# A change to a kernel

A Trainium2 kernel in raw Bass. Each change is traced through the code before it is run; then its result is given, and at the end why.

## The inputs

From the reference program:

~~~python
kernel_name = 'mk_sandwich_d1_jaxref_r8_d8c8e3'
~~~

The reference program's inputs, by name, type and shape:

~~~text
L0_attn_x: float32 [1, 2048, 128]
L0_attn_w_attn: float32 [384, 128]
L0_attn_w_proj: float32 [128, 128]
L0_ffn_Wqkv: float32 [6, 128, 3072]
L0_ffn_q_scale: float32 [6, 64]
L0_ffn_k_scale: float32 [6, 64]
L0_ffn_Wo: float32 [6, 1024, 128]
L0_ffn_ln_g: float32 [6, 128]
L0_ffn_ln_b: float32 [6, 128]
L0_ffn_W1: float32 [6, 128, 682]
L0_ffn_b1: float32 [6, 682]
L0_ffn_W2: float32 [6, 341, 128]
L0_ffn_b2: float32 [6, 128]
~~~

## The kernel

This version passes the check below. Parts that the changes do not touch are left out, as marked.

~~~python
from contextlib import ExitStack
import concourse.bass as bass
from concourse import mybir
F32 = mybir.dt.float32
BF16 = mybir.dt.bfloat16
ALU = mybir.AluOpType
ACT = mybir.ActivationFunctionType
AX = mybir.AxisListType
P = 128
WINDOW = 32
DIM_HEAD = 64
QK_SCALE = 8.0
# ... lines 13 to 16 left out
BANK = 512
PARTS = 3
HEADS1 = 16
def sandwich_kernel(nc, x_in, w_attn, w_proj, wqkv, q_scale, k_scale, wo, ln_g, ln_b, w1, b1, w2, b2,
                    rot_tables, halo_factor, window_mask, out):
    T, C = x_in.shape[1], x_in.shape[2]
    NT = T // P
    NCH = T // BANK
    DK = C // HEADS1
    DEPTH = wqkv.shape[0]
    INNER = wqkv.shape[2] // 3
# ... lines 28 to 30 left out
    NF = 3
# ... lines 32 to 50 left out
    with outer:
# ... lines 52 to 74 left out
        Y = sb("Y", [P, T + 1])
# ... lines 76 to 102 left out
        with ExitStack() as ctx:
# ... lines 104 to 110 left out
            turned = [ps(f"turned{b}", [P, BANK]) for b in range(2)]
# ... lines 112 to 115 left out
            proj_full, proj_free = sem1("proj_full"), sem1("proj_free")
# ... lines 117 to 214 left out
        with ExitStack() as ctx:
# ... lines 216 to 250 left out
            with nc.Block() as block:
# ... lines 252 to 298 left out
                def _(g):
# ... lines 300 to 304 left out
                    with loop(g, 0, HEADS1 // 2 - 1) as it:
                        for s in range(2):
                            h = it * 2 + s
                            g.wait_ge(pv_done, U * (h + 1))
                            g.tensor_copy(Vh[s][:, :, 0:DK],
                                          v_all[:, :, bass.ds((h + 2) * DK, DK)]).then_inc(vh_made, 1)
# ... lines 311 to 383 left out
                def _(pe):
# ... lines 385 to 417 left out
                    def values(h, s, u):
                        c, j = pv_units[u]
                        off = max(0, j - 4 * c) * P
                        pe.wait_ge(exp_done, h * U + (u + 1))
                        if j == 0 and (not isinstance(h, int) or NCH * h + c >= 2):
                            pe.wait_ge(o_free, NCH * h + (c - 1))
                        mm = pe.matmul(o_bank[c % 2][0:DK + 1, off:BANK], Vh[s][:, j, :], probs[u % 4][:, off:BANK],
                                       start=(j == 0), stop=(j == 4 * c + 3), skip_group_check=True)
                        mm.then_inc(pv_done, 1)
# ... lines 427 to 451 left out
        with ExitStack() as ctx:
# ... lines 453 to 465 left out
            with nc.Block() as block:
# ... lines 467 to 490 left out
                def _(a):
                    for n in range(NT // 4):
                        a.wait_ge(a_full, n + 1)
                        a.activation(att[:, 4 * n:4 * n + 4, :], banks[n % 2][:].rearrange("p (n c) -> p n c", n=4),
                                     ACT.Copy).then_inc(a_free, 1)
                    ln1[1](a)
                    ln2[1](a)
                    for n in range(NT // 4):
                        a.wait_ge(t_full, n + 1)
                        a.activation(Y[:, 1 + n * BANK:1 + (n + 1) * BANK], tbanks[n % 2][:],
                                     ACT.Copy).then_inc(t_free, 1)
# ... lines 502 to 518 left out
                                                ident[:])
                        last.then_inc(t_full, 1)
            clear_semaphores(ctx)
        with ExitStack() as ctx:
            sb, ps, sem2 = alloc(ctx)
            NCHK = INNER // BANK
# ... lines 525 to 531 stand in the diff
            wqkv_sb = sb("wqkv_sb", [P, 3 * INNER])
            wo_sb = sb("wo_sb", [P, PAIRS, P])
            w1_sb = sb("w1_sb", [P, 2 * FF])
            w2_sb = sb("w2_sb", [FW[0], NF, P])
            g_col, b_col, b2_col = sb("g_col", [P, 1]), sb("b_col", [P, 1]), sb("b2_col", [P, 1])
            b1_col = sb("b1_col", [FW[0], 2, NF])
# ... lines 538 to 543 left out
            xs = [sb(f"xs{s}", [P, P]) for s in range(2)]
            tab = [sb(f"tab{s}", [P, 4, DIM_HEAD]) for s in range(2)]
            squares = [sb(f"squares{m}", [P, HC, DIM_HEAD]) for m in range(QKC)]
            ssum = [sb(f"ssum{m}", [P, HC]) for m in range(QKC)]
            rnorm = [sb(f"rnorm{m}", [P, HC]) for m in range(QKC)]
            raw = [sb(f"raw{m}", [P, HC, DIM_HEAD]) for m in range(QKC)]
            qk_n = [sb(f"qk_n{m}", [P, HC, DIM_HEAD]) for m in range(QKC)]
            prod_c = [sb(f"prod_c{m}", [P, HC, DIM_HEAD]) for m in range(QKC)]
            prod_s = [sb(f"prod_s{m}", [P, HC, DIM_HEAD]) for m in range(QKC)]
# ... lines 553 to 572 left out
            pj = [ps(f"pj{b}", [P, BANK]) for b in range(2)]
# ... lines 574 to 581 left out
            wqk_loaded, wv_loaded, wo_loaded, ffn_loaded = (
                sem2(x) for x in ("wqk_loaded", "wv_loaded", "wo_loaded", "ffn_loaded"))
            shifted, tabled = sem2("shifted"), sem2("tabled")
            proj_full = per("wproj_full", 6)
            squared, copied, summed, clamped, rsqrted, normed = (
                per(x, QKC) for x in ("squared", "copied", "summed", "clamped", "rsqrted", "normed"))
            v_made = per("v_made", 2)
            cos_done, sin_done = per("cos_done", QKC), per("sin_done", QKC)
            turn_full, turn_taken = per("wturn_full", QKC), per("wturn_taken", QKC)
            halo_made, odd_made = sem2("halo_made"), sem2("odd_made")
            sc_full, sc_max, sc_taken, exped, den_made, rden_made, prob_made = (
                per(x, 2) for x in ("wsc_full", "sc_max", "sc_taken", "exped", "den_made", "rden_made", "prob_made"))
            pt_full, pt_taken = per("pt_full", 2), per("pt_taken", 2)
            pv_full, pv_taken = per("pv_full", 4), per("pv_taken", 4)
            wo_full, z_made = sem2("wo_full"), sem2("z_made")
            y_made = sem2("y_made")
            f_shifted, f_turned, f_stats, f_mv, f_eps, f_rstd, f_rows, f_back, f_xn = (
                sem2(x) for x in ("f_shifted", "f_turned", "f_stats", "f_mv", "f_eps", "f_rstd", "f_rows",
                                  "f_back", "f_xn"))
            gate_full, val_full, gated, hid_made = (per(x, NF) for x in ("gate_full", "val_full", "gated", "hid_made"))
            f_out = sem2("f_out")
# ... lines 603 to 613 stand in the diff
            }
            def start_ahead(eng, name):
                for q in ahead[name]:
                    eng.sem_inc(q, COUNT0)
            def done(n):
                return n + 1
            def odd_done(n):
                return 32 * (n + 1)
            def chunk_done(f):
                return f + 1 + NCH
            SLOTS = BANK // P
            ALL = ("qk", "turn", "attend", "out", "ffn")
            def run_slots(eng, chunk):
                everything = [ALL] * SLOTS
                chunk(0, 0, [ALL[:k + 1] for k in range(SLOTS)])
                with loop(eng, 0, DEPTH - 1) as l:
                    with loop(eng, 1, NCH) as c:
                        chunk(l, c, everything)
                    chunk(l + 1, 0, everything)
                with loop(eng, 1, NCH) as c:
# ... lines 634 to 637 left out
            def layer_start(c):
                return isinstance(c, int) and c == 0
            def tile_at(c, k):
                return (NT + k if k < 0 else k) if layer_start(c) else c * SLOTS + k
            def ffn_chunk(l, c):
                return l * NCH + c + (COUNT0 - 1), (NCH - 1 if layer_start(c) else c - 1)
            def ffn_layers(l, c):
                return l if layer_start(c) else l + 1
# ... lines 646 to 652 left out
            with nc.Block() as block:
                @block.sync
                def _(sp):
                    sp.sem_inc(odd_made, 32 * COUNT0)
# ... lines 657 to 662 left out
                    def shift_values(n, s):
                        sp.wait_ge(v_made[0], done(n))
                        sp.wait_ge(v_made[1], done(n))
                        sp.dma_start(v_odd[s][WINDOW:P, :], v_even[s][0:P - WINDOW, :]).then_inc(odd_made, 16)
                        sp.dma_start(v_odd[s][0:WINDOW, :], v_even[1 - s][P - WINDOW:P, :]).then_inc(odd_made, 16)
                    def load_projection(l, m, loaded):
                        sp.wait_ge(consts_loaded, 16 * CONSTS)
                        sp.wait_ge(proj_full[m], l * NT + COUNT0)
                        cols = slice(m * BANK, (m + 1) * BANK)
                        sp.dma_start(wqkv_sb[:, cols],
                                     wqkv[bass.ds(l, 1), :, cols].rearrange("a c n -> (a c) n")).then_inc(loaded, 16)
                    def load_out_weights(l):
                        sp.wait_ge(consts_loaded, 16 * CONSTS)
                        sp.wait_ge(wo_full, l * NT + COUNT0)
                        sp.dma_start(wo_sb[:], wo[bass.ds(l, 1), :, :].rearrange("a (n p) c -> p (a n) c", p=P)
                                     ).then_inc(wo_loaded, 16)
                    def load_ffn(l):
                        sp.wait_ge(consts_loaded, 16 * CONSTS)
                        sp.wait_ge(y_made, l * NCH + (NCH + COUNT0))
                        wl = bass.ds(l, 1)
                        for dst, src in ((g_col, ln_g), (b_col, ln_b), (b2_col, b2)):
                            sp.dma_start(dst[:], src[wl, :].rearrange("a p -> p a")).then_inc(ffn_loaded, 16)
                        for k in range(2):
                            for j in range(NF):
                                sp.dma_start(b1_col[0:FW[j], k, j:j + 1],
                                             b1[wl, k * FF + FO[j]:k * FF + FO[j] + FW[j]].rearrange("a p -> p a")
                                             ).then_inc(ffn_loaded, 16)
                        sp.dma_start(w1_sb[:], w1[wl, :, :].rearrange("a c n -> (a c) n")).then_inc(ffn_loaded, 16)
                        for j in range(NF):
                            sp.dma_start(w2_sb[0:FW[j], j, :],
                                         w2[wl, FO[j]:FO[j] + FW[j], :].rearrange("a c n -> (a c) n")
                                         ).then_inc(ffn_loaded, 16)
# ... lines 695 to 715 left out
                def _(g):
# ... lines 717 to 721 left out
                    def make_table(n, l, i, s):
                        g.wait_ge(consts_loaded, 16 * CONSTS)
                        g.wait_ge(cos_done[QKC - 1], done(n - 2))
                        g.wait_ge(sin_done[QKC - 1], done(n - 2))
                        scales = qk_scales[:, bass.ds(l, 1), :, :].rearrange("p a k d -> p (a k) d")
                        g.tensor_tensor(tab[s][:], rot[:, bass.ds(i, 1), :, :].rearrange("p a k d -> p (a k) d"),
                                        scales, ALU.mult).then_inc(tabled, 1)
                    def power(n, m):
                        g.wait_ge(clamped[m], done(n))
                        g.wait_ge(normed[m], done(n - 1))
                        g.tensor_tensor(rnorm[m][:], ssum[m][:], minus_half[:, 0:HC], ALU.pow).then_inc(rsqrted[m], 1)
                    def sines(n, m, s):
                        g.wait_ge(normed[m], done(n))
                        g.wait_ge(tabled, done(n))
                        g.wait_ge(turn_full[m], done(n - 1))
                        sine_product(g, m, s)
                    def ffn_power(f):
                        g.wait_ge(f_eps, done(f))
                        g.tensor_tensor(frstd[:], frstd[:], minus_half[:, 0:4], ALU.pow).then_inc(f_rstd, 1)
                    def chunk(l, c, slots):
                        f, _ = ffn_chunk(l, c)
                        for k, stages in enumerate(slots):
# ... lines 744 to 760 stand in the diff
                def _(v):
                    start_ahead(v, "vector")
                    v.sem_inc(y_made, COUNT0 + NCH)
# ... lines 764 to 775 stand in the diff
                        v.wait_ge(summed[m], done(n))
                        v.tensor_scalar(ssum[m][:], ssum[m][:], NORM_EPS ** 2, None, ALU.max).then_inc(clamped[m], 1)
                    def rotate(n, m, s):
                        v.wait_ge(copied[m], done(n))
                        v.wait_ge(rsqrted[m], done(n))
                        v.wait_ge(sin_done[m], done(n - 1))
                        v.tensor_tensor(qk_n[m][:], raw[m][:], rnorm[m][:].unsqueeze(2).broadcast_to([P, HC, DIM_HEAD]),
                                        ALU.mult).then_inc(normed[m], 1)
                        v.wait_ge(normed[m], done(n))
                        v.wait_ge(turn_full[m], done(n - 1))
                        v.wait_ge(tabled, done(n))
                        k = 2 * (m // NCHK)
                        v.tensor_tensor(prod_c[m][:], qk_n[m][:],
                                        tab[s][:, k, :].unsqueeze(1).broadcast_to([P, HC, DIM_HEAD]),
                                        ALU.mult).then_inc(cos_done[m], 1)
                        if m not in SIN_ON_GPSIMD:
                            sine_product(v, m, s)
                    def halo(n, s):
                        for m in range(NCHK, QKC):
                            v.wait_ge(turn_taken[m], done(n - 1))
# ... lines 796 to 798 left out
                    def soft_in(n, b):
                        v.wait_ge(sc_full[b], done(n))
                        src = sb_[b][:].rearrange("p (g k) -> p g k", g=G)
                        v.tensor_reduce(smax[b][:], src, AX.X, ALU.max).then_inc(sc_max[b], 1)
                        v.wait_ge(sc_max[b], done(n))
                        v.wait_ge(prob_made[b], done(n - 1))
                        v.tensor_tensor(ssx[b][:], src, smax[b][:].unsqueeze(2).broadcast_to([P, G, 2 * WINDOW]),
                                        ALU.subtract).then_inc(sc_taken[b], 1)
                    def soft_out(n, b):
                        v.wait_ge(exped[b], done(n))
                        v.tensor_reduce(den[b][:], ssx[b][:], AX.X, ALU.add).then_inc(den_made[b], 1)
                        v.wait_ge(den_made[b], done(n))
                        v.reciprocal(rden[b][:], den[b][:]).then_inc(rden_made[b], 1)
                        v.wait_ge(rden_made[b], done(n))
                        v.wait_ge(pt_full[b], done(n - 1))
                        v.tensor_tensor(probs[b][:], ssx[b][:],
                                        rden[b][:].unsqueeze(2).broadcast_to([P, G, 2 * WINDOW]),
                                        ALU.mult).then_inc(prob_made[b], 1)
                    def add_stream(n, i):
                        v.wait_ge(wo_full, done(n))
                        v.tensor_tensor(Z[:, bass.ds(i * P + 1, P)], ub[0][:, 0:P], Y[:, bass.ds(i * P + 1, P)],
                                        ALU.add).then_inc(z_made, 1)
# ... lines 821 to 832 left out
                    def ffn_rows(f):
                        v.wait_ge(f_rstd, done(f))
                        for k in range(4):
                            last = v.tensor_scalar(xr[:, k, :], tb[0][:, k * P:(k + 1) * P], mv[:, k, 0:1],
                                                   frstd[:, k:k + 1], ALU.subtract, ALU.mult)
                        last.then_inc(f_rows, 1)
                    def hidden(f, j):
                        v.wait_ge(val_full[j], done(f))
                        v.wait_ge(gated[j], done(f))
                        v.wait_ge(f_out, done(f - 1))
                        v.scalar_tensor_tensor(out=hid[j][0:FW[j], :], in0=pj[1][0:FW[j], :],
                                               scalar=b1_col[0:FW[j], 0, j:j + 1], in1=gate[j][0:FW[j], :],
                                               op0=ALU.add, op1=ALU.mult).then_inc(hid_made[j], 1)
                    def add_ffn(f, place):
                        v.wait_ge(f_out, done(f))
                        cols = bass.ds(place * BANK + 1, BANK)
                        v.scalar_tensor_tensor(out=Y[:, cols], in0=tb[0][:], scalar=b2_col[:, 0:1], in1=Z[:, cols],
                                               op0=ALU.add, op1=ALU.add).then_inc(y_made, 1)
                    def chunk(l, c, slots):
                        f, place = ffn_chunk(l, c)
                        for k, stages in enumerate(slots):
# ... lines 854 to 903 stand in the diff
                        a.activation(squares[m][:], pj[m % 2][:].rearrange("p (h d) -> p h d", h=HC),
                                     ACT.Square).then_inc(squared[m], 1)
                        a.wait_ge(normed[m], done(n - 1))
                        a.activation(raw[m][:], pj[m % 2][:].rearrange("p (h d) -> p h d", h=HC),
                                     ACT.Copy).then_inc(copied[m], 1)
                    def take_v(n, k, s):
                        a.wait_ge(proj_full[QKC + k], done(n))
                        a.wait_ge(pv_full[3], done(n - 2))
                        a.wait_ge(odd_made, odd_done(n - 1))
                        a.activation(v_even[s][:, k * BANK:(k + 1) * BANK], pj[k][:], ACT.Copy).then_inc(v_made[k], 1)
                    def take_q(n, m):
                        a.wait_ge(turn_full[m], done(n))
                        a.wait_ge(sc_full[1], done(n - 1))
                        for h in range(2):
                            rows = slice(h * half, (h + 1) * half)
                            last = a.activation(qbd[rows, m * PC:(m + 1) * PC, :, h, :],
                                                tb[m % 2][rows, :].rearrange("p (a w q) -> p a w q", a=PC, w=NW), ACT.Copy)
                        last.then_inc(turn_taken[m], 1)
                    def take_k(n, m, s):
                        a.wait_ge(turn_full[m], done(n))
                        a.wait_ge(halo_made, done(n - 1))
                        a.wait_ge(sc_full[1], done(n - 2))
                        k = m - NCHK
                        a.activation(kt[s][:, k * PC:(k + 1) * PC, WINDOW:KW],
                                     tb[m % 2][:].rearrange("p (a t) -> p a t", a=PC), ACT.Copy).then_inc(turn_taken[m], 1)
                    def exps(n, b):
                        a.wait_ge(sc_taken[b], done(n))
                        a.activation(ssx[b][:], ssx[b][:], ACT.Exp, scale=QK_SCALE).then_inc(exped[b], 1)
                    def take_pt(n, b):
                        a.wait_ge(pt_full[b], done(n))
                        a.wait_ge(pv_full[3], done(n - 1))
                        for w in range(2):
                            rows = slice(w * half, (w + 1) * half)
                            last = a.activation(ptbd[rows, b * PC:(b + 1) * PC, :, w, :],
                                                ub[b][rows, :].rearrange("p (a g q) -> p a g q", a=PC, g=2), ACT.Copy)
                        last.then_inc(pt_taken[b], 1)
                    def take_o(n, u):
                        a.wait_ge(pv_full[u], done(n))
                        a.wait_ge(wo_full, done(n - 1))
                        for h in range(2):
                            rows = slice(h * half, (h + 1) * half)
                            src = ub[u % 2][rows, :].rearrange("p (aw h q) -> p aw h q", h=2, q=2 * WINDOW)[:, :, h, :]
                            last = a.activation(ot[rows, 2 * u:2 * u + 2, :].rearrange("p a (w q) -> p (a w) q", w=2),
                                                src, ACT.Copy)
                        last.then_inc(pv_taken[u], 1)
                    def ffn_shift(n, f, place):
                        a.wait_ge(z_made, done(n))
                        a.wait_ge(f_turned, done(f - 1))
                        a.activation(sx[0:half, :], Z[0:half, bass.ds(place * BANK + 1, BANK)], ACT.Copy)
                        a.activation(sx[half:P, :], Z[half:P, bass.ds(place * BANK, BANK)],
                                     ACT.Copy).then_inc(f_shifted, 1)
                    def ffn_scale(f):
                        a.wait_ge(f_back, done(f))
                        a.wait_ge(val_full[NF - 1], done(f - 1))
                        a.activation(xn[:], tb[1][:], ACT.Identity, bias=b_col[:, 0:1],
                                     scale=g_col[:, 0:1]).then_inc(f_xn, 1)
                    def gelu(f, j):
                        a.wait_ge(gate_full[j], done(f))
                        a.wait_ge(hid_made[j], done(f - 1))
                        a.activation(gate[j][0:FW[j], :], pj[0][0:FW[j], :], ACT.Gelu,
                                     bias=b1_col[0:FW[j], 1, j:j + 1]).then_inc(gated[j], 1)
                    def chunk(l, c, slots):
                        f, place = ffn_chunk(l, c)
                        for k, stages in enumerate(slots):
# ... lines 968 to 1034 stand in the diff
                        pe.wait_ge(sin_done[m], done(n))
                        if m < 2:
                            pe.wait_ge(turn_taken[m + 2], done(n - 1))
                            if out_f is not None and m == 0:
                                pe.wait_ge(y_made, chunk_done(out_f))
                            if norm_f is not None and m == 1:
                                pe.wait_ge(f_xn, done(norm_f))
                        else:
                            pe.wait_ge(turn_taken[m - 2], done(n))
# ... lines 1044 to 1049 left out
                    def scores(n, first, b, s):
                        pe.wait_ge(sc_taken[b], done(n - 1))
                        for m in (b, b + 2):
                            pe.wait_ge(turn_taken[m], done(n))
# ... lines 1054 to 1068 left out
                    def turn_probs(n, b):
# ... lines 1070 to 1072 left out
                        else:
                            pe.wait_ge(pv_taken[3], done(n - 1))
# ... lines 1075 to 1078 left out
                    def values(n, u, s):
                        pe.wait_ge(pt_taken[u // 2], done(n))
                        if u < 2:
                            pe.wait_ge(pt_taken[u], done(n))
                            if u == 0:
                                pe.wait_ge(odd_made, odd_done(n))
                                pe.wait_ge(v_made[1], done(n))
                        else:
                            pe.wait_ge(pv_taken[u - 2], done(n))
# ... lines 1088 to 1097 left out
                    def project_out(n):
                        pe.wait_ge(pv_taken[2], done(n))
                        pe.wait_ge(pv_taken[3], done(n))
                        for pair in range(PAIRS):
                            last = pe.matmul(ub[0][:, 0:P], wo_sb[:, pair, :], ot[:, pair, :], start=(pair == 0),
                                             stop=(pair == PAIRS - 1))
                        last.then_inc(wo_full, 1)
                    def ffn_turn(n, f, turned):
                        pe.wait_ge(f_shifted, done(f))
                        if turned:
                            pe.wait_ge(turn_taken[2], done(n))
# ... lines 1109 to 1131 stand in the diff
                            col = (FF if k == 0 else 0) + FO[j]
                            pe.matmul(pj[k][0:FW[j], :], w1_sb[:, col:col + FW[j]], xn[:], start=True,
                                      stop=True).then_inc(full[j], 1)
                    def ffn_out(f):
                        for j in range(NF):
                            pe.wait_ge(hid_made[j], done(f))
                        for j in range(NF):
                            last = pe.matmul(tb[0][:], w2_sb[0:FW[j], j, :], hid[j][0:FW[j], :], start=(j == 0),
                                             stop=(j == NF - 1))
                        last.then_inc(f_out, 1)
                    def chunk(l, c, slots):
                        f, _ = ffn_chunk(l, c)
                        for k, stages in enumerate(slots):
# ... lines 1145 to 1195 stand in the diff
                    run_slots(pe, chunk)
            clear_semaphores(ctx)
        with ExitStack() as ctx:
            sb, ps, sem1 = alloc(ctx)
            tbanks = [ps(f"fbank{b}", [P, BANK]) for b in range(2)]
            rows = sb("rows", [P, NT, P])
            t_full, t_free, out_made, stored = sem1("l_full"), sem1("l_free"), sem1("out_made"), sem1("stored")
            ln3 = norm_steps("ln3", yrow, rows, sb("ln_sq3", [P, NT, P]))
            with nc.Block() as block:
                @block.tensor
                def _(pe):
                    for n in range(NT // 4):
                        if n >= 2:
                            pe.wait_ge(t_free, n - 1)
                        for j in range(4):
                            t = 4 * n + j
                            last = pe.transpose(tbanks[n % 2][:, j * P:(j + 1) * P], Y[:, 1 + t * P:1 + (t + 1) * P], ident[:])
                        last.then_inc(t_full, 1)
                @block.scalar
                def _(a):
                    for n in range(NT // 4):
                        a.wait_ge(t_full, n + 1)
                        a.activation(yrow[:, 4 * n:4 * n + 4, :], tbanks[n % 2][:].rearrange("p (n c) -> p n c", n=4),
                                     ACT.Copy).then_inc(t_free, 1)
# ... lines 1220 to 1234 left out
def shape_constants(T):
    import numpy as np
    half = np.arange(0, DIM_HEAD, 2, dtype=np.float32)
# ... lines 1238 to 1241 left out
    power = (np.arange(T) % P - P // 2) / (WINDOW // 2)
# ... lines 1243 to 1251 left out
    hidden = (key < q) | (key > q + WINDOW) | np.zeros((1, 2, 1), bool)
    before = (p[:, None, None] < P // 2) & (np.arange(2)[None, :, None] == 0) & (key < WINDOW)
# ... lines 1254 to 1275 left out
~~~

## The check

Each version is built for the chip and then run in the instruction-level simulator with its race detector on. The run must end, and the outputs must be finite and agree with the reference within bounds. A version can fail by a data race, a semaphore race, a deadlock, NaN or inf, wrong values, a read of memory that it has not written, or a refusal by the build. The simulator fills memory that was never written with NaN and refuses most reads of bytes that still belong to an earlier tile.

## Change 1, to the kernel above

~~~diff
--- before.py
+++ after.py
@@ -525,7 +525,7 @@
             HC = BANK // DIM_HEAD
             PC = PAIRS // NCHK
             QKC = 2 * NCHK
-            SIN_ON_GPSIMD = (2, 3)
+            SIN_ON_GPSIMD = ()
             CONSTS = 7
             FFN_LOADS = 4 + 3 * NF
             KW = WINDOW + P
@@ -603,11 +603,11 @@
             COUNT0 = 2
             ahead = {
                 "gpsimd": (tabled, *rsqrted, *[sin_done[m] for m in SIN_ON_GPSIMD], f_rstd),
-                "vector": (shifted, *summed, *clamped, *normed, *cos_done,
+                "vector": (*summed, *clamped, *normed, *cos_done,
                            *[sin_done[m] for m in range(QKC) if m not in SIN_ON_GPSIMD], halo_made, *sc_max,
                            *sc_taken, *den_made, *rden_made, *prob_made, z_made, f_stats, f_mv, f_eps, f_rows,
                            *hid_made),
-                "scalar": (*squared, *copied, *v_made, *turn_taken, *exped, *pt_taken, *pv_taken,
+                "scalar": (shifted, *squared, *copied, *v_made, *turn_taken, *exped, *pt_taken, *pv_taken,
                            f_shifted, f_xn, *gated),
                 "tensor": (*proj_full, *turn_full, *sc_full, *pt_full, *pv_full, wo_full,
                            f_turned, f_back, *gate_full, *val_full, f_out),
@@ -744,17 +744,17 @@
                             n, s = count_of(l, c, k), k % 2
                             if "turn" in stages:
                                 for m in SIN_ON_GPSIMD:
-                                    if m != 0:
-                                        sines(n - 1, m, 1 - s)
+                                    sines(n - 1, m, 1 - s)
                             if "qk" in stages:
                                 make_table(n, l, tile_at(c, k), s)
+                            if "qk" in stages:
+                                power(n, 0)
+                                power(n, 1)
                             if "ffn" in stages and k == 2:
                                 ffn_power(f)
                             if "qk" in stages:
-                                for m in range(QKC):
-                                    power(n, m)
-                                    if m == 1 and 0 in SIN_ON_GPSIMD:
-                                        sines(n, 0, s)
+                                power(n, 2)
+                                power(n, 3)
                     g.wait_ge(consts_loaded, 16 * CONSTS)
                     run_slots(g, chunk)
                 @block.vector
@@ -764,12 +764,6 @@
                     v.memset(Z[:, 0:1], 0.0)
                     v.wait_ge(consts_loaded, 16 * CONSTS)
                     v.tensor_copy(wmask[:], wmask_f[:]).then_inc(mask_made, 1)
-                    half = P // 2
-                    def shift_tile(n, l, c, i, s):
-                        v.wait_ge(y_made, l * NCH + c + (COUNT0 + 1))
-                        v.wait_ge(proj_full[5], done(n - 2))
-                        v.tensor_copy(xs[s][0:half, :], Y[0:half, bass.ds(i * P + 1, P)])
-                        v.tensor_copy(xs[s][half:P, :], Y[half:P, bass.ds(i * P, P)]).then_inc(shifted, 1)
                     def sums(n, m):
                         v.wait_ge(squared[m], done(n))
                         v.tensor_reduce(ssum[m][:], squares[m][:], AX.X, ALU.add).then_inc(summed[m], 1)
@@ -854,50 +848,51 @@
                             n, s = count_of(l, c, k), k % 2
                             qk, turn, attend = (x in stages for x in ALL[:3])
                             norm, mlp = ("ffn" in stages and k == x for x in (2, 3))
-                            if turn:
-                                rotate(n - 1, 1, 1 - s)
                             if attend:
                                 soft_in(n - 2, 0)
+                                soft_in(n - 2, 1)
+                                soft_out(n - 2, 0)
                             if turn:
                                 rotate(n - 1, 2, 1 - s)
-                            if attend:
-                                soft_in(n - 2, 1)
-                                soft_out(n - 2, 0)
+                            if "out" in stages:
+                                add_stream(n - 3, tile_at(c, k - 3))
                             if turn:
                                 rotate(n - 1, 3, 1 - s)
                             if attend:
                                 soft_out(n - 2, 1)
-                            if "out" in stages:
-                                add_stream(n - 3, tile_at(c, k - 3))
+                            if qk:
+                                sums(n, 0)
+                                sums(n, 1)
+                            if mlp:
+                                v.wait_ge(ffn_loaded, 16 * FFN_LOADS * ffn_layers(l, c))
+                                hidden(f, 0)
                             if turn:
                                 halo(n - 1, 1 - s)
-                            if qk:
-                                shift_tile(n, l, c, tile_at(c, k), s)
                             if norm:
                                 ffn_stats(f)
                             if mlp:
-                                v.wait_ge(ffn_loaded, 16 * FFN_LOADS * ffn_layers(l, c))
-                                hidden(f, 0)
-                            if norm and not qk:
-                                ffn_rows(f)
-                            if qk:
-                                sums(n, 0)
-                                if norm:
-                                    ffn_rows(f)
-                                sums(n, 1)
-                            if mlp:
                                 hidden(f, 1)
                             if qk:
+                                rotate(n, 0, s)
+                            if norm:
+                                ffn_rows(f)
+                            if mlp:
+                                hidden(f, 2)
+                            if qk:
                                 sums(n, 2)
-                                rotate(n, 0, s)
+                                rotate(n, 1, s)
                                 sums(n, 3)
                             if mlp:
-                                hidden(f, 2)
                                 add_ffn(f, place)
                     run_slots(v, chunk)
                 @block.scalar
                 def _(a):
                     half = P // 2
+                    def shift_tile(n, l, c, i, s):
+                        a.wait_ge(y_made, l * NCH + c + (COUNT0 + 1))
+                        a.wait_ge(proj_full[5], done(n - 2))
+                        a.activation(xs[s][0:half, :], Y[0:half, bass.ds(i * P + 1, P)], ACT.Copy)
+                        a.activation(xs[s][half:P, :], Y[half:P, bass.ds(i * P, P)], ACT.Copy).then_inc(shifted, 1)
                     def take_qk(n, m):
                         a.wait_ge(proj_full[m], done(n))
                         a.wait_ge(summed[m], done(n - 1))
@@ -968,67 +963,84 @@
                             n, s = count_of(l, c, k), k % 2
                             qk, turn, attend = (x in stages for x in ALL[:3])
                             norm, mlp = ("ffn" in stages and k == x for x in (2, 3))
+                            if qk:
+                                shift_tile(n, l, c, tile_at(c, k), s)
                             if attend:
                                 exps(n - 2, 0)
+                            if qk:
+                                take_qk(n, 0)
+                            if attend:
                                 exps(n - 2, 1)
+                            if qk:
+                                take_qk(n, 1)
+                            if mlp:
+                                a.wait_ge(ffn_loaded, 16 * FFN_LOADS * ffn_layers(l, c))
+                                ffn_scale(f)
+                                if turn:
+                                    take_v(n - 1, 0, 1 - s)
+                                    take_v(n - 1, 1, 1 - s)
+                                    take_q(n - 1, 0)
+                                    take_q(n - 1, 1)
+                                gelu(f, 0)
+                                if turn:
+                                    take_k(n - 1, 2, 1 - s)
+                                    take_k(n - 1, 3, 1 - s)
+                                if attend:
+                                    take_pt(n - 2, 0)
+                                    take_pt(n - 2, 1)
+                                gelu(f, 1)
+                                if attend:
+                                    take_o(n - 2, 0)
+                                    take_o(n - 2, 1)
+                                gelu(f, 2)
+                                if attend:
+                                    take_o(n - 2, 2)
+                                    take_o(n - 2, 3)
+                                if qk:
+                                    take_qk(n, 2)
+                                    take_qk(n, 3)
+                                continue
                             if turn:
                                 take_q(n - 1, 0)
                                 take_q(n - 1, 1)
-                                take_k(n - 1, 2, 1 - s)
-                                take_k(n - 1, 3, 1 - s)
+                                take_v(n - 1, 0, 1 - s)
+                                take_v(n - 1, 1, 1 - s)
                             if norm:
                                 ffn_shift(n - 3, f, place)
                             if turn:
-                                take_v(n - 1, 0, 1 - s)
-                                take_v(n - 1, 1, 1 - s)
-                            if mlp:
-                                gelu(f, 0)
+                                take_k(n - 1, 2, 1 - s)
+                                take_k(n - 1, 3, 1 - s)
                             if attend:
                                 take_pt(n - 2, 0)
                                 take_pt(n - 2, 1)
                             if qk:
-                                take_qk(n, 0)
-                                take_qk(n, 1)
+                                take_qk(n, 2)
                             if attend:
                                 take_o(n - 2, 0)
                                 take_o(n - 2, 1)
-                            if mlp:
-                                gelu(f, 1)
                             if qk:
-                                take_qk(n, 2)
                                 take_qk(n, 3)
-                            if mlp:
-                                gelu(f, 2)
                             if attend:
                                 take_o(n - 2, 2)
                                 take_o(n - 2, 3)
-                            if norm:
-                                a.wait_ge(ffn_loaded, 16 * FFN_LOADS * ffn_layers(l, c))
-                                ffn_scale(f)
                     start_ahead(a, "scalar")
                     a.wait_ge(inits, 4)
                     run_slots(a, chunk)
                 @block.tensor
                 def _(pe):
-                    def project_qk(n, m, s, mlp_f):
+                    def project(n, m, s, ffn_f=None, alone=False):
                         if m == 0:
                             pe.wait_ge(shifted, done(n))
+                        if ffn_f is not None and m % 2 == 0:
+                            pe.wait_ge(gated[NF - 1], done(ffn_f))
+                            pe.wait_ge(hid_made[NF - 1], done(ffn_f))
                         if m < 2:
-                            pe.wait_ge(v_made[m], done(n - 1))
+                            pe.wait_ge(copied[m + 2], done(n - 1))
+                        elif m < QKC:
+                            pe.wait_ge(*((copied[m - 2], done(n)) if alone else (v_made[m - 2], done(n - 1))))
                         else:
-                            pe.wait_ge(copied[m - 2], done(n))
-                        if mlp_f is not None and m % 2 == 0:
-                            pe.wait_ge(gated[m // 2], done(mlp_f))
-                            pe.wait_ge(hid_made[m // 2], done(mlp_f))
+                            pe.wait_ge(*((copied[m - 2], done(n)) if alone else (copied[m - QKC], done(n + 1))))
                         pe.matmul(pj[m % 2][:], xs[s][:], wqkv_sb[:, m * BANK:(m + 1) * BANK], start=True,
-                                  stop=True).then_inc(proj_full[m], 1)
-                    def project_v(n, k, s, after_f):
-                        if after_f is not None and k == 0:
-                            pe.wait_ge(gated[NF - 1], done(after_f))
-                            pe.wait_ge(hid_made[NF - 1], done(after_f))
-                        pe.wait_ge(copied[2 + k], done(n))
-                        m = QKC + k
-                        pe.matmul(pj[k][:], xs[s][:], wqkv_sb[:, m * BANK:(m + 1) * BANK], start=True,
                                   stop=True).then_inc(proj_full[m], 1)
                     def turn_qk(n, m, out_f, norm_f):
                         pe.wait_ge(cos_done[m], done(n))
@@ -1109,23 +1121,17 @@
                         for k in range(4):
                             last = pe.transpose(tb[0][:, k * P:(k + 1) * P], sx[:, k * P:(k + 1) * P], ident[:])
                         last.then_inc(f_turned, 1)
-                    def ffn_turn_back(n, f, turned):
+                    def ffn_turn_back(f):
                         pe.wait_ge(f_rows, done(f))
-                        if turned:
-                            pe.wait_ge(turn_taken[3], done(n))
                         for k in range(4):
                             last = pe.transpose(tb[1][:, k * P:(k + 1) * P], xr[:, k, :], ident[:])
                         last.then_inc(f_back, 1)
-                    def feature(n, f, j, stages):
+                    def feature(n, f, j, turned):
                         if j == 0:
                             pe.wait_ge(f_xn, done(f))
-                        if j == 0 and "turn" in stages:
-                            pe.wait_ge(v_made[0], done(n - 1))
-                            pe.wait_ge(v_made[1], done(n - 1))
-                        elif j > 0 and "qk" in stages:
-                            pe.wait_ge(copied[2 * j - 2], done(n))
-                            pe.wait_ge(copied[2 * j - 1], done(n))
-                        elif j > 0:
+                            for q in v_made:
+                                pe.wait_ge(q, done(n - 1 if turned else n - 4))
+                        else:
                             pe.wait_ge(gated[j - 1], done(f))
                             pe.wait_ge(hid_made[j - 1], done(f))
                         for k, full in ((0, gate_full), (1, val_full)):
@@ -1145,51 +1151,68 @@
                             n, s = count_of(l, c, k), k % 2
                             qk, turn, attend = (x in stages for x in ALL[:3])
                             norm, mlp = ("ffn" in stages and k == x for x in (2, 3))
+                            after = f - 1 if k == 0 else None
                             if attend:
                                 scores(n - 2, layer_start(c) and k == 2, 0, s)
                                 scores(n - 2, layer_start(c) and k == 2, 1, s)
+                            if mlp:
+                                ffn_turn_back(f)
+                            if qk:
+                                if k == 0 and layer_start(c):
+                                    pe.wait_ge(wqk_loaded, (l + 1) * (16 * QKC))
+                                project(n, 0, s)
+                                project(n, 1, s)
                             if "out" in stages:
                                 if k == 3 and layer_start(c):
                                     pe.wait_ge(wo_loaded, (l + 1) * 16)
                                 project_out(n - 3)
+                            if mlp:
+                                pe.wait_ge(ffn_loaded, 16 * FFN_LOADS * ffn_layers(l, c))
+                                if turn:
+                                    project(n - 1, 4, 1 - s)
+                                    project(n - 1, 5, 1 - s)
+                                    turn_qk(n - 1, 0, None, f)
+                                    turn_qk(n - 1, 1, None, f)
+                                feature(n, f, 0, turn)
+                                if turn:
+                                    turn_qk(n - 1, 2, None, f)
+                                    turn_qk(n - 1, 3, None, f)
+                                if attend:
+                                    turn_probs(n - 2, 0)
+                                    turn_probs(n - 2, 1)
+                                feature(n, f, 1, turn)
+                                if attend:
+                                    values(n - 2, 0, s)
+                                    values(n - 2, 1, s)
+                                feature(n, f, 2, turn)
+                                if attend:
+                                    values(n - 2, 2, s)
+                                    values(n - 2, 3, s)
+                                if qk:
+                                    project(n, 2, s, f)
+                                    project(n, 3, s, f)
+                                ffn_out(f)
+                                continue
                             if turn:
-                                after = f - 1 if k == 0 else None
-                                for m in range(QKC):
-                                    turn_qk(n - 1, m, after, f if mlp else None)
+                                turn_qk(n - 1, 0, after, None)
+                                turn_qk(n - 1, 1, after, None)
                                 if k == 1 and layer_start(c):
                                     pe.wait_ge(wv_loaded, (l + 1) * (16 * 2))
-                                project_v(n - 1, 0, 1 - s, after)
-                                project_v(n - 1, 1, 1 - s, after)
-                            if norm:
-                                ffn_turn(n - 1, f, turn)
-                            if mlp:
-                                pe.wait_ge(ffn_loaded, 16 * FFN_LOADS * ffn_layers(l, c))
-                                feature(n, f, 0, stages)
+                                project(n - 1, 4, 1 - s, None, not qk)
+                                project(n - 1, 5, 1 - s, None, not qk)
+                                turn_qk(n - 1, 2, after, None)
+                                turn_qk(n - 1, 3, after, None)
                             if attend:
                                 turn_probs(n - 2, 0)
                                 turn_probs(n - 2, 1)
+                            if norm:
+                                ffn_turn(n - 1, f, turn)
                             if qk:
-                                if k == 0 and layer_start(c):
-                                    pe.wait_ge(wqk_loaded, (l + 1) * (16 * QKC))
-                                project_qk(n, 0, s, f if mlp else None)
-                                project_qk(n, 1, s, f if mlp else None)
+                                project(n, 2, s, None, not turn)
+                                project(n, 3, s, None, not turn)
                             if attend:
-                                values(n - 2, 0, s)
-                                values(n - 2, 1, s)
-                            if mlp:
-                                feature(n, f, 1, stages)
-                            if qk:
-                                project_qk(n, 2, s, f if mlp else None)
-                                project_qk(n, 3, s, f if mlp else None)
-                            if mlp:
-                                feature(n, f, 2, stages)
-                            if attend:
-                                values(n - 2, 2, s)
-                                values(n - 2, 3, s)
-                            if norm:
-                                ffn_turn_back(n - 1, f, turn)
-                            if mlp:
-                                ffn_out(f)
+                                for u in range(4):
+                                    values(n - 2, u, s)
                     start_ahead(pe, "tensor")
                     pe.wait_ge(mask_made, 1)
                     pe.wait_ge(inits, 4)
~~~

### Trace

1. The diff, in order.
 - `SIN_ON_GPSIMD = ()`: all four sine products are now on the vector engine.
 - `ahead`: `shifted` moves from the vector list to the scalar list.
 - gpsimd chunk: `power` is split around `ffn_power`; `sines` becomes dead.
 - vector: `shift_tile` is removed; the chunk is reordered. `rotate(n,1)` now runs in the same slot as `rotate(n,0)`, and `rotate(2)`, `rotate(3)` run one slot later.
 - scalar: `shift_tile` is added as two ACT copies into `xs[s]`; the chunk gets an `mlp` branch ending in `continue`.
 - tensor: `project` replaces `project_qk` and `project_v` (banks `pj[0]`, `pj[1]`); `ffn_turn_back` loses its `turn_taken[3]` wait; `feature` has new waits; the chunk is reordered, with `ffn_turn` late in slot 2.

2. Semaphore owners. With `SIN_ON_GPSIMD` empty, `ahead["vector"]` holds all four `sin_done`, and vector alone increments them. `shifted` is preset and incremented by scalar alone. Each semaphore keeps one incrementing engine, so this closes.

3. `xs` operands. `Y[half:P, bass.ds(i * P, P)]` starts at partition 64, as the vector copy did, and ACT reads and writes SBUF. Column `i*P` can belong to the previous chunk. At layer start c=0, column 0 is the pad. `y_made` is on a single vector queue and counts cumulatively, so the wait covers earlier chunks. The first half has no increment of its own, but ACT is strict FIFO and the second copy carries it. The reuse wait `proj_full[5]` at done(n-2) covers the reader of `xs[s]`. Is m=5 still the last projection of tile n-2? Its tile's m=4,5 are issued a slot later than its m=0..3. Yes.

4. `pj` banks in a regular slot (k=0,1,2). PE issues P0(n), P1(n), P4(n-1), P5(n-1), P2(n), P3(n).
 - P0(n) waits `copied[2]` at done(n-1), the previous occupant of `pj[0]`.
 - P4(n-1) has m=4, alone false, and waits `copied[0]` at done((n-1)+1)=done(n). The occupant is P0(n), so this matches.
 - P2(n) waits `v_made[0]` at done(n-1), matching P4(n-1).
 `take_qk` does Square and Copy on one queue, so `copied` covers both reads.

5. `pj` banks in slot k=3 (mlp). P0, P1, P4(n-1), P5(n-1), then features, then P2(n), P3(n) with `ffn_f=f`.
 - Feature 0 waits both `v_made` at done(n-1). Features 1 and 2 wait `gated[j-1]` and `hid_made[j-1]`.
 - P2 has m%2==0, so it waits `gated[2]` and `hid_made[2]`. P3 follows it in PE order, so both banks are free.
 - The next slot's P0 waits `copied[2]` of that tile. This closes.

6. Edge slots. The first chunk begins with qk only.
 - k=0 prologue: P0, P1, then P2, P3 with alone=`not turn`=True, waiting `copied[0]` at done(n). This is right.
 - First slots of a later layer: does a pipeline with all stages mix layers? `run_slots` uses `everything` for `chunk(l + 1, 0, ...)`, so slot 0 handles tile n of the new layer and tile n-1 of the old one. P4(n-1) at k=0 then uses old V weights; the new ones are awaited at k==1 before `project(n-1,4)`. This keeps the old position. `load_projection` gates on `proj_full[m]`.
 - Drain, turn without qk: project(n-1,4) with alone=True waits `copied[2]` at done(n-1), the occupant P2(n-1). This is right.
 - A drain mlp slot without turn: feature 0 waits `v_made` at done(n-4). Drain slot indices are in left-out lines, but the last tile is plausibly N-1 and mlp comes at n=N+3, so n-4=N-1. This is consistent.

7. First chunk, slot 3: `chunk(0,0,[ALL[:k+1]...])` gives k=3 the stages qk, turn, attend, out, and no ffn, so P2(n) has no `ffn_f` and `not turn` is False. P2 waits `v_made` at done(n-1). Fine.

8. FFN across slots 2 and 3. In slot 2 PE issues `ffn_turn(n-1, f, turn)` after turns 2 and 3 and `turn_probs`. It writes `tb[0]` and waits `turn_taken[2]` at done(n-1), the last reader of `tb[0]`. `ffn_shift` waits `z_made` at done(n-3); vector's `add_stream` in slot 2 runs after `rotate(n-1,2)`.
 Then `ffn_stats` and `ffn_rows` (vector, slot 2) read `tb[0]`. `ffn_turn_back(f)` in slot 3 writes `tb[1]`; the previous occupant is turn 3 of tile n-2 (slot-3 numbering), read by `take_k(n-1,3)` of slot 2. Does something cover it? PE in slot 3 first runs `scores(n-2, …)`, which waits `turn_taken[m]` for m in (b, b+2) at done(n-2). That includes `turn_taken[3]` of exactly that tile. This is the line that closes the removed wait. In the drain without attend, an earlier slot's scores cover it: the last tile's scores come one slot after its turns.

9. `tb` in slot 3. `turn_qk(n-1,0,None,f)` must write `tb[0]` after `ffn_rows` has read it. `ffn_turn_back` waited `f_rows` earlier on PE. `turn_qk(…,1,…)` waits `f_xn`, the reader of `tb[1]`. Then `ffn_out` writes `tb[0]` after turn 2 of tile n-1. Its reader is `take_k(n-1,2)`. Is there a wait before `ffn_out`? `ffn_out` itself waits only `hid_made[0..2]`. Before it, `hid_made[2]` follows `gated[2]`, from `gelu(f,2)`, which scalar issues after `take_k(n-1,2)` on its strict FIFO. The chain is therefore take_k → gelu(f,2) `gated[2]` → hidden(f,2) → `hid_made[2]` → PE. The order is real and carried by completion. It closes.
 The next slot's `turn_qk(m=0)` waits `y_made` at `chunk_done(out_f)`, with after=f-1 for k==0. This matches.

10. Deadlock trace, slot 3.
 - Vector: soft_in 0, soft_in 1, soft_out 0, rotate(n-1,2), add_stream, rotate(n-1,3), soft_out 1, sums 0,1, hidden 0, halo, hidden 1, rotate(n,0), hidden 2, sums 2, rotate(n,1), sums 3, add_ffn.
 - Scalar: shift, exps 0, take_qk 0, exps 1, take_qk 1, ffn_scale, take_v, take_q, gelu 0, take_k, take_pt, gelu 1, take_o, gelu 2, take_o, take_qk 2,3.
 - PE: as in step 5.
 `rotate(n-1,2)` needs `copied[2]` of tile n-1, from the previous slot, and `power` of n-1. `take_qk(n,0)` waits `normed[0]` at done(n-1), from the previous slot. `take_qk(n,2)` waits `normed[2]` at done(n-1), earlier in this slot. `halo(n-1)` needs take_k, which needs turns 2,3, issued after feature 0 (waits `f_xn`, `v_made`); neither needs halo. hidden 0 precedes halo and needs gelu 0 and feature 0. hidden 1 needs gelu 1, after take_pt, which needs turn_probs and soft_out 1. `rotate(n,0)` waits `turn_full[0]` at done(n-1), already issued on PE. hidden 2 needs gelu 2 after take_o 0,1. `sums(n,2)` needs P2, after hidden 2. No cycle.

11. Slot 3, gpsimd: make_table(n) waits `cos_done[3]` and `sin_done[3]` at done(n-2), from the previous slot. power 0,1 need sums 0,1. power 2 needs sums 2; power 3 needs sums 3. `rotate(n,1)` waits `rsqrted[1]`, before power 2. In slot 2, `ffn_power(f)` follows power 0,1 and precedes power 2,3; vector's `ffn_rows` follows `rotate(n,0)`, and `ffn_stats` precedes it. Slot 2's `ffn_stats` needs `ffn_turn`, which needs take_k(n-1,2), after rotate 2, and also ffn_shift and turn_probs(n-2), all after rotate 3 and soft_out 1; halo waits take_k. None needs later vector work.
 Scalar slot 2: take_k precedes take_pt and take_qk(n,2). P2 comes after `ffn_turn`; take_pt before it needs turn_probs, issued ahead. Fine.

12. `take_o` and `ub` in slot 3. `project_out(n-3)` writes `ub[0]` after P0, P1, and waits `pv_taken[2]`, `pv_taken[3]` at done(n-3). The next `ub` user is turn_probs, whose wait for `z_made` lies in partly omitted lines unchanged by the diff. `scores` uses `sb_`, separate.
 Removed order: halo formerly followed soft work for n-2; its kt slot is the other parity, and the halo body is partly omitted. `take_k(n-1)` waits `sc_full[1]` at done(n-3), unaffected.

13. `tab[s]` and `prod_s`: sines on vector wait `tabled` and `turn_full[m]` at done(n-1) within `rotate`, and `normed[m]` at done(n), so `sine_product` has the guards `sines` had. GpSimd's overwrite of `tab[s]` waits only m=3; is m=3 last on vector for that tile? Rotates 0,1 run in slot n and 2,3 in slot n+1, so yes, on one in-order queue.

14. Weighing. No fault was followed to failure. The riskiest new access is `ffn_out`'s write of `tb[0]`, closed by `pe.wait_ge(hid_made[j], done(f))` through `gelu(f, 2)` queued after `take_k`; next is `ffn_turn_back`, closed by the `turn_taken` waits in `scores`. Residual risk lies in the left-out `turn_qk` and `halo` lines. The forecast is a pass.

Verdict before the run: it passes the check (chance of passing: 77 in 100).

### Result

The version passed the check.

## Why change 1 passed

A near version failed with a data race:

~~~text
PsumBankConflict: PSUM bank conflict (core 0): Activation READ(pj0) and the earlier PE WRITE(pj0) both use PSUM bank 0, partitions 0-31, and nothing orders them: the earlier instruction is PE instruction #2527 and engine Activation is only synchronized with PE instructions through #2525.
Prior Instruction I-7517 :  PE Matmult wait:S[v_made0]>=2 out=[dt.float32@pj0_set:[[512, 128], [1, 512]]] in=[dt.float32@wqkv_sb_set+1024:[[3072, 128], [1, 512]], dt.float32@xs0_set:[[128, 128], [1, 128]]] start_tensor_calc=True stop_tensor_calc=True tile_size=(128, 128) tile_position=(0, 0)  update:S[wproj_full2]++1
[cut]
~~~

From that version to this one (the hunks that bear on the fault; 9 others are left out):

~~~diff
--- before.py
+++ after.py
@@ -1010,19 +1029,16 @@
                 @block.tensor
                 def _(pe):
-                    def project(n, m, s, ffn_f, after_k=False):
+                    def project(n, m, s, ffn_f=None, alone=False):
                         if m == 0:
                             pe.wait_ge(shifted, done(n))
                         if ffn_f is not None and m % 2 == 0:
-                            j = {0: NF - 1, 4: 0, 2: 1}[m]
-                            pe.wait_ge(gated[j], done(ffn_f))
-                            pe.wait_ge(hid_made[j], done(ffn_f))
+                            pe.wait_ge(gated[NF - 1], done(ffn_f))
+                            pe.wait_ge(hid_made[NF - 1], done(ffn_f))
                         if m < 2:
                             pe.wait_ge(copied[m + 2], done(n - 1))
                         elif m < QKC:
-                            pe.wait_ge(v_made[m - 2], done(n - 1))
-                        elif after_k:
-                            pe.wait_ge(copied[m - QKC + 2], done(n))
+                            pe.wait_ge(*((copied[m - 2], done(n)) if alone else (v_made[m - 2], done(n - 1))))
                         else:
-                            pe.wait_ge(copied[m - QKC], done(n + 1))
+                            pe.wait_ge(*((copied[m - 2], done(n)) if alone else (copied[m - QKC], done(n + 1))))
                         pe.matmul(pj[m % 2][:], xs[s][:], wqkv_sb[:, m * BANK:(m + 1) * BANK], start=True,
                                   stop=True).then_inc(proj_full[m], 1)
@@ -1176,18 +1209,9 @@
                                 ffn_turn(n - 1, f, turn)
                             if qk:
-                                project(n, 2, s, f if mlp else None)
-                                project(n, 3, s, f if mlp else None)
+                                project(n, 2, s, None, not turn)
+                                project(n, 3, s, None, not turn)
                             if attend:
-                                values(n - 2, 0, s)
-                                values(n - 2, 1, s)
-                            if mlp:
-                                feature(n, f, 2, stages)
-                            if attend:
-                                values(n - 2, 2, s)
-                                values(n - 2, 3, s)
-                            if norm:
-                                ffn_turn_back(n - 1, f, turn)
-                            if mlp:
-                                ffn_out(f)
+                                for u in range(4):
+                                    values(n - 2, u, s)
                     start_ahead(pe, "tensor")
                     pe.wait_ge(mask_made, 1)
~~~

The easiest break is the first slot, whose stages are only `("qk",)`. `project(n, 2, ...)` reuses `pj[0]` after `project(n, 0, s)`. In the full pipeline `v_made[0]` at `done(n - 1)` also implies that `copied[0]` of tile n was awaited, because project 4 of tile n-1 sits between them. In the first slot no such projection runs, and `start_ahead` has already raised `v_made` to `COUNT0 = 2`.

The near version waited there on `pe.wait_ge(v_made[m - 2], done(n - 1))`. Its message prints `v_made0>=2` on the matmul that increments `wproj_full2`: the preset alone meets that wait. Activation was synchronized only through PE #2525, likely projection 0, while #2527 wrote `pj0`; the reading instruction is likely `take_qk(n, 0)`.

The passing version calls `project(n, 2, s, None, not turn)`, so `alone` is true and the wait becomes `copied[m - 2], done(n)`. Before change 1, `project_qk` had that wait for every m from 2 up. The deciding rule comes from the message, and the PSUM page agrees: two engines must not touch one bank and quadrant at once.

On a chip. No chip run of this version is shown, and a pass in the simulator leaves that open.

The trace in hindsight. Step 6 decided it: the prologue's "alone=`not turn`=True" wait on `copied[0]` is the line that the near version lacked. Step 14 instead named `ffn_out` the riskiest access, which the near run does not bear on. Step 11 is false in "ffn_shift and turn_probs(n-2), all after rotate 3 and soft_out 1": `ffn_shift` waits `z_made`, from `add_stream`, which the vector queue issues before `rotate(n-1, 3)`; no cycle follows. Step 10 ("halo(n-1) needs take_k, which needs turns 2,3, issued after feature 0") misreads `halo`: its printed wait is `v.wait_ge(turn_taken[m], done(n - 1))` and the call is `halo(n - 1, 1 - s)`, so that wait is for the `take_k` of tile n-2, from the previous slot; the wait is weaker than the trace says. Step 12 calls "halo formerly followed soft work for n-2" a removed order, but the new vector chunk still issues `soft_out(n - 2, 1)` before `halo(n - 1, 1 - s)`. Steps 6 (the drain's "plausibly N-1"), 12 (the `z_made` wait of `turn_probs`) and 13 (the body of `sine_product`) rested on left-out lines. The pass settles, for the simulator, the doubts over drain counts, `halo` and `turn_qk`.

To carry over. When a reordered pipeline replaces a direct wait on a bank's last reader by a wait on a later stage's semaphore, test the first slot, where that stage does not run and a preset count already satisfies the wait.
